# A change to a kernel

A Trainium2 kernel in Tile. Each change is traced through the code before it is run; then its result is given, and at the end why.

## The inputs

From the reference program:

~~~python
kernel_name = 'mk_conv_seq_d4_conv_nchw512_0ebaa5'
~~~

The reference program's inputs, by name, type and shape:

~~~text
x: float32 [8, 512, 32, 32]
L0_conv_gn_scale: float32 [512]
L0_conv_gn_bias: float32 [512]
L0_conv_qkv_w: float32 [1536, 512]
L0_conv_qkv_b: float32 [1536]
L0_conv_proj_w: float32 [512, 512]
L0_conv_proj_b: float32 [512]
L0_conv_inl_w: float32 [512, 512]
L0_conv_inl_b: float32 [512]
L1_conv_Wq: float32 [64, 512]
L1_conv_bq: float32 [64]
L1_conv_Wk: float32 [64, 512]
L1_conv_bk: float32 [64]
L1_conv_Wv: float32 [512, 512]
L1_conv_bv: float32 [512]
L2_conv_bias: float32 [512]
L2_conv_up_filter: float32 [12]
L2_conv_down_filter: float32 [12]
L3_conv_router_w: float32 [8, 512]
L3_conv_router_b: float32 [8]
L3_conv_w1: float32 [8, 128, 512, 1, 1]
L3_conv_w2: float32 [8, 128, 128, 3, 3]
L3_conv_w3: float32 [8, 512, 128, 1, 1]
L3_conv_g1: float32 [128]
L3_conv_b1: float32 [128]
L3_conv_m1: float32 [128]
L3_conv_v1: float32 [128]
L3_conv_g2: float32 [128]
L3_conv_b2: float32 [128]
L3_conv_m2: float32 [128]
L3_conv_v2: float32 [128]
L3_conv_g3: float32 [512]
L3_conv_b3: float32 [512]
L3_conv_m3: float32 [512]
L3_conv_v3: float32 [512]
~~~

## The kernel

This version passes the check below. Parts that the changes do not touch are left out, as marked.

~~~python
from contextlib import ExitStack, nullcontext
import concourse.bass as bass
import concourse.tile as tile
from concourse import mybir
from concourse.bass import ts
from concourse.masks import make_identity
from concourse._compat import with_exitstack
F32 = mybir.dt.float32
BF16 = mybir.dt.bfloat16
AF = mybir.ActivationFunctionType
ALU = mybir.AluOpType
AX = mybir.AxisListType
PSUM = bass.MemoryType.PSUM
DRAM = bass.MemoryType.DRAM
P = 128
B, C, H, W = 8, 512, 32, 32
S = H * W
CC = C // P
SC = S // P
HALF = 512
NH = 8
HD = C // NH
NE = 8
NTAP = 12
SQRT2 = 2.0 ** 0.5
UR, UC = 8, 16
IR, IC = 9, 14
OR, OC = 9, 14
EDGE = 3
NT = 8
QR = C // 2
WX = 2 * C + 9 * P
WU = 2 * C + 12 * P
PARTS = ("A11", "A12", "-A22", "S1", "S2", "S3", "S4")
BOUND = 1e20
def tile_conv_sequence(tc: tile.TileContext, a: dict, out: bass.AP):
    redo = tile_sequence(tc, a, out, False)
    with tc.If(redo > 0):
        tile_sequence(tc, a, out, True)
@with_exitstack
def tile_sequence(ctx: ExitStack, tc: tile.TileContext, a: dict, out: bass.AP, shifted: bool):
    nc = tc.nc
    run = "s" if shifted else "u"
    const = ctx.enter_context(tc.tile_pool(name=f"const_{run}", bufs=1))
    big = ctx.enter_context(tc.tile_pool(name=f"big_{run}", bufs=7))
    work = ctx.enter_context(tc.tile_pool(name=f"work_{run}", bufs=2))
    small = ctx.enter_context(tc.tile_pool(name=f"small_{run}", bufs=4))
    spill = ctx.enter_context(tc.tile_pool(name=f"spill_{run}", bufs=1, space=DRAM))
    ps_sc = ctx.enter_context(tc.tile_pool(name=f"ps_sc_{run}", bufs=2, space=PSUM))
    ps_tp = ctx.enter_context(tc.tile_pool(name=f"ps_tp_{run}", bufs=2, space=PSUM))
    ps_mm = ctx.enter_context(tc.tile_pool(name=f"ps_mm_{run}", bufs=2, space=PSUM))
    def big_tile(name, shape):
        return big.tile(shape, F32, tag="big", name=name)
    def bank(pool=None, name="mm"):
        pool = pool or ps_mm
        return pool.tile([P, HALF], F32, tag="bank", name=name)
    def tmp(name, n=HALF):
        if n == HALF:
            return work.tile([P, n], F32, tag="half", name=name, bufs=2)
        return work.tile([P, n], F32, tag="tmp", name=name, bufs=6)
    def sums(name):
        return work.tile([P, S], F32, tag="sums", name=name, bufs=2)
    def load_x(b):
        t = big_tile(f"x_{b}", [P, CC, S])
        for cc in range(CC):
            nc.sync.dma_start(t[:, cc, :], a["x"][b, ts(cc, P), :])
        return t
    x_next = load_x(0)
    ident = const.tile([P, P], F32, name="ident")
    make_identity(nc, ident)
    group_mean = const.tile([P, P], F32, name="group_mean")
# ... lines 72 to 74 left out
    eps = const.tile([P, 1], F32, name="eps")
    nc.vector.memset(eps, 1e-5)
    def load_const(key, pool=const):
        t = pool.tile(list(a[key].shape), F32, name=key, bufs=1)
        nc.gpsimd.dma_start(t, a[key])
        return t
    gn_scale, gn_bias = load_const("gn_scale"), load_const("gn_bias")
    qkv_b, inl_b, proj_b = load_const("qkv_b"), load_const("inl_b"), load_const("proj_b")
    ones = const.tile([P, P], F32, name="ones")
    nc.vector.memset(ones, 1.0)
    seen = const.tile([P, HALF], F32, name="seen")
    nc.vector.memset(seen, 0.0)
    NG = 2 * CC
    seen_sums = const.tile([P, B, 2 * NG], F32, name="seen_sums")
    nc.vector.memset(seen_sums, 0.0)
    v_row = const.tile([P, C], F32, name="v_row")
    qk1_b = const.tile([P, 1], F32, name="qk1_b")
    nc.gpsimd.dma_start(qk1_b[0:HD, :], a["bq"])
    nc.gpsimd.dma_start(qk1_b[HD:P, :], a["bk"])
    row_bias = const.tile([P, C], F32, name="row_bias")
    bias2 = tmp("bias2")
    up_op = const.tile([P, UR * UC], F32, name="up_op")
    up_left_op = const.tile([P, UR * UC], F32, name="up_left_op")
    dn_op = const.tile([P, OR * OC], F32, name="dn_op")
    up63_op = const.tile([P, P], F32, name="up63_op")
    nc.vector.memset(up63_op, 0.0)
    dn63_op = const.tile([P, 3 * W], F32, name="dn63_op")
    def layer2_constants():
        both = big_tile("setup", [P, 2, S])
        setup, apart = both[:, 0, :], both[:, 1, :]
        used = [0]
        def scratch(name, n):
            used[0] += n
            assert used[0] <= S, used
            return setup[:, used[0] - n : used[0]]
        counts = {
            "part": ([1, 1], 0, 1), "tap": ([1, NTAP], 0, 0),
            "first_in": ([IR, (P - 1) // IR], IR, 0), "first_up": ([UC, (P - 1) // UC], UC, 0),
            "first_in63": ([3, (P - 1) // 3], 3, 0),
# ... lines 114 to 118 left out
        for name, (pattern, base, per_partition) in counts.items():
            t = counts[name] = scratch(name, pattern[1])
            nc.gpsimd.iota(
                t, [pattern], base=base, channel_multiplier=per_partition,
                allow_small_or_imprecise_dtypes=True,
            )
        taps_up, taps_dn = scratch("taps_up", NTAP), scratch("taps_dn", NTAP)
# ... lines 126 to 128 left out
        def wide(t, n):
            return t.unsqueeze(1).to_broadcast([P, n, NTAP])
        def placed(name, idx, taps):
            n = idx.shape[1]
            t = scratch(f"placed_{name}", n)
            at = apart[:, 0 : n * NTAP].rearrange("p (n k) -> p n k", k=NTAP)
            nc.vector.tensor_tensor(
                at, idx.unsqueeze(2).to_broadcast([P, n, NTAP]), wide(tap, n), ALU.is_equal
            )
            nc.vector.tensor_tensor(at, at, wide(taps, n), ALU.mult)
            nc.vector.tensor_reduce(t, at, AX.X, ALU.add)
            return t
        tap, part = counts["tap"], counts["part"]
        def rows_of(name, width):
            row = scratch(f"row_{name}", 1)
            first = counts[f"first_{name}"]
            nc.vector.tensor_scalar(first, first, part, None, ALU.is_le)
            nc.vector.tensor_reduce(row, first, AX.X, ALU.add)
            col = scratch(f"col_{name}", 1)
            nc.vector.scalar_tensor_tensor(col, row, float(-width), part, ALU.mult, ALU.add)
            return row, col
        def tap_index(name, mul, by):
            t = counts[name]
            add = scratch(f"add_{name}", 1)
            nc.vector.tensor_scalar_mul(add, by, float(mul))
            nc.vector.tensor_scalar_add(t, t, add)
            return t
        def outer(op, rows, cols):
            nr, ncol = rows.shape[1], cols.shape[1]
            nc.vector.tensor_tensor(
                op.rearrange("p (r c) -> p r c", c=ncol),
                rows.unsqueeze(2).to_broadcast([P, nr, ncol]),
                cols.unsqueeze(1).to_broadcast([P, nr, ncol]),
                ALU.mult,
            )
        yield
# ... lines 165 to 172 left out
        indices |= {
            "ur63": tap_index("ur63", -2, in_r), "uc63": tap_index("uc63", -2, in_c),
            "dr63": counts["dr63"], "dc63": tap_index("dc63", -1, part),
        }
        yield
# ... lines 178 to 185 left out
                yield
            cols = placed(col, indices[col], taps)
            outer(op, rows[row], cols)
            yield
    ypad = [
        spill.tile([(H + 5) * W, C], F32, name=f"ypad_{run}_{i}", tag=f"ypad_{i}") for i in range(2)
    ]
    rim0 = tmp("rim0")
    nc.gpsimd.memset(rim0, 0.0)
    def late_loads():
        nc.sync.dma_start(v_row, a["v_b"].partition_broadcast(P))
        nc.sync.dma_start(row_bias, a["bv"].partition_broadcast(P))
        nc.sync.dma_start(bias2, a["bias"].partition_broadcast(P))
        for t in ypad:
            nc.sync.dma_start(t[0 : 3 * W], rim0[0 : 3 * W])
            nc.sync.dma_start(t[(H + 3) * W :], rim0[0 : 2 * W])
    pooled = const.tile([P, CC, B], F32, name="pooled")
    router_w = const.tile([P, CC, NE], F32, name="router_w")
    router_b = const.tile([P, NE], F32, name="router_b")
    rw = const.tile([P, B, NE], F32, name="rw")
    mixed = [spill.tile([P, WX], F32, name=f"mixed_{run}_{b}", tag=f"mixed_{b}") for b in range(B)]
    def pooled_mean(b):
        mean = small.tile([P, CC], F32, tag="mean", bufs=1, name=f"mean_{b}")
        nc.vector.tensor_scalar_mul(mean, pooled[:, :, b], 1.0 / S)
        return mean
    def route(b, mean):
        ps = bank(ps_tp, f"router_{b}")
        for cc in range(CC):
            nc.tensor.matmul(
                ps[:, 0:NE], mean[:, cc : cc + 1].to_broadcast([P, P]), router_w[:, cc, :],
                start=(cc == 0), stop=(cc == CC - 1),
            )
        nc.vector.tensor_add(rw[:, b, :], ps[:, 0:NE], router_b)
        nc.scalar.activation(rw[:, b, :], rw[:, b, :], AF.Sigmoid)
    def premix(b, halves=False):
        half, slots = NE // 2, 2 if halves else 3
        read = big_tile(f"experts_{b}", [P, 2, NE, QR])
        pieces = [(at, min(QR, WX - at)) for at in range(0, WX, QR)]
        views, made = {}, {}
        def load(i):
            at, n = pieces[i]
            slot = i % slots
            if slot < 2:
                views[i] = [read[:, slot, ts(h, half), 0:n] for h in range(2)]
                nc.sync.dma_start(read[:, slot, :, 0:n], a["experts"][:, :, at : at + n])
                return
            views[i] = [
                sums(f"experts_{b}_{i}_{h}").rearrange("p (e n) -> p e n", e=half)[:, :, 0:n]
                for h in range(2)
            ]
            for h in range(2):
                nc.sync.dma_start(views[i][h], a["experts"][:, ts(h, half), at : at + n])
        for i in range(slots):
            load(i)
        yield
        for i, (at, n) in enumerate(pieces):
            lo, hi = views.pop(i)
            def scaled(e):
                for h, t in enumerate((lo, hi)):
                    which = e + half * h
                    nc.scalar.activation(
                        t[:, e, :], t[:, e, :], AF.Copy, scale=rw[:, b, which : which + 1]
                    )
            def added(dst, x, y):
                nc.gpsimd.tensor_add(dst, x, y)
            if i % 2 == 0:
                acc = tmp(f"mix_{b}_{i}", S if halves else HALF)
            dst = acc[:, (i % 2) * QR : (i % 2) * QR + n]
            scaled(0)
            scaled(1)
            if halves:
                yield
            added(lo[:, 0:2, :], lo[:, 0:2, :], hi[:, 0:2, :])
            scaled(2)
            added(lo[:, 2, :], lo[:, 2, :], hi[:, 2, :])
            added(lo[:, 0, :], lo[:, 0, :], lo[:, 2, :])
            scaled(3)
            added(lo[:, 3, :], lo[:, 3, :], hi[:, 3, :])
            added(lo[:, 1, :], lo[:, 1, :], lo[:, 3, :])
            added(dst, lo[:, 0, :], lo[:, 1, :])
            if i % 2 == 1 or i == len(pieces) - 1:
                first = at + n - (i % 2 * QR + n)
                nc.gpsimd.dma_start(mixed[b][:, first : at + n], acc[:, 0 : at + n - first])
            if i + slots < len(pieces):
                load(i + slots)
            yield
    spilled = [spill.tile([C, S], F32, name=f"spill_{run}_{b}", tag=f"spill_{b}") for b in range(B)]
    def row_shifts(name, q, k, dst):
        neg_max = small.tile([P, SC], F32, tag="neg_max", name=f"neg_max_{name}")
        for ic in range(SC):
            ps = ps_sc.tile([P, S], F32, tag="scores", name=f"rows_{name}_{ic}")
            for h in range(2):
                nc.tensor.matmul(
                    ps[:, ts(h, HALF)], q[h][:, ts(ic, P)], k[h], start=True, stop=True
                )
            nc.vector.tensor_reduce(neg_max[:, ic : ic + 1], ps, AX.X, ALU.max, negate=True)
        ps = ps_sc.tile([P, S], F32, tag="scores", name=f"shift_{name}")
        for ic in range(SC):
            nc.tensor.transpose(ps[0:1, ts(ic, P)], neg_max[:, ic : ic + 1], ident)
        for d in dst:
            nc.vector.tensor_copy(d, ps[0:1, :])
    def scores_T(ps, k, q, shift):
        for r in range(2):
            nc.tensor.matmul(ps[r], k[r], q[r], start=True, stop=(shift is None))
        if shift is not None:
            for r in range(2):
                nc.tensor.matmul(
                    ps[r], ones[HD * r : HD * r + 1, :], shift[r], start=False, stop=True
                )
    def channel_stats(b, x):
        stats = sums(f"stats_{b}")[:, 0 : CC * 2 * 6].rearrange(
            "p (c h s) -> p c h s", c=CC, h=2
        )
        mv = small.tile([P, CC, 2], F32, tag="mv", bufs=2, name=f"mv_{b}")
        for cc in range(CC):
            for h in range(2):
                nc.vector.bn_stats(stats[:, cc, h, :], x[:, cc, ts(h, HALF)])
            nc.vector.bn_aggr(mv[:, cc, :], stats[:, cc, :, :].rearrange("p h s -> p (h s)"))
        return mv
    def norm_factors(b, mv):
        mean_c, var_c = mv[:, :, 0], mv[:, :, 1]
        ps = bank(ps_tp, f"gn_mean_{b}")
        nc.tensor.matmul(ps[:, 0:CC], group_mean, mean_c, start=True, stop=True)
        mean = small.tile([P, CC], F32, tag="gmean", bufs=2, name=f"gmean_{b}")
        nc.vector.tensor_copy(mean, ps[:, 0:CC])
        dev = small.tile([P, CC], F32, tag="gdev", bufs=2, name=f"gdev_{b}")
        nc.vector.tensor_sub(dev, mean_c, mean)
        nc.vector.tensor_mul(dev, dev, dev)
        nc.vector.tensor_add(dev, dev, var_c)
        ps = bank(ps_tp, f"gn_var_{b}")
        nc.tensor.matmul(ps[:, 0:CC], group_mean, dev, start=True, stop=True)
        mul = small.tile([P, CC], F32, tag="gmul", bufs=2, name=f"gmul_{b}")
        nc.scalar.activation(mul, ps[:, 0:CC], AF.Sqrt, bias=eps)
        nc.vector.reciprocal(mul, mul)
        nc.vector.tensor_mul(mul, mul, gn_scale)
        add = small.tile([P, CC], F32, tag="gadd", bufs=2, name=f"gadd_{b}")
        nc.vector.tensor_mul(add, mean, mul)
        nc.vector.tensor_sub(add, gn_bias, add)
        return mul, add
    def group_norm(b, x, mul, add):
        h = big_tile(f"h_{b}", [P, CC, S])
        for cc in range(CC):
            nc.vector.tensor_scalar(
                h[:, cc, :], x[:, cc, :], mul[:, cc : cc + 1], add[:, cc : cc + 1],
                ALU.mult, ALU.add,
            )
        return h
    def project(ps, w, col, src, sh):
        for cc in range(CC):
            nc.tensor.matmul(
                ps, w[:, cc, col : col + P], src[:, cc, ts(sh, HALF)],
                start=(cc == 0), stop=(cc == CC - 1),
            )
    stored = {
        key: spill.tile([P, len(PARTS), 2, QR], F32, name=f"stored_{run}_{key}", tag=f"w_{key}")
        for key in ("q", "k", "v", "inl", "proj", "v1")
    }
    def weight(key, b):
        if not b:
            return weight_sums(key, *weight_quarters(key, tmp(f"raw_{key}", S)))
        t = wpool.tile([P, len(PARTS), 2, QR], F32, tag="w", name=f"w_{key}_{b}", bufs=3)
        nc.sync.dma_start(t, stored[key])
        return t
    def weight_quarters(key, raw):
        t = wpool.tile([P, len(PARTS), 2, QR], F32, tag="w", name=f"w_{key}_0", bufs=3)
        src = a["qkv_wT"][:, "qkv".index(key) * C :] if key in "qkv" else a[key + "_wT"]
        raw = raw.rearrange("p (a cc o) -> p a cc o", a=2, o=QR)
        a21, a22 = raw[:, 0], raw[:, 1]
        for dst, i, j in ((t[:, 0], 0, 0), (t[:, 1], 0, 1), (a21, 1, 0), (a22, 1, 1)):
            nc.sync.dma_start(
                dst, src[j * QR : j * QR + QR, i * QR : i * QR + QR].rearrange(
                    "(cc p) o -> p cc o", p=P
                )
            )
        return t, a21, a22
    def weight_sums(key, t, a21, a22, held=None):
        if held is not None:
            for i in (3, 5, 2):
                nc.gpsimd.tensor_copy(t[:, i, 0, 0:1], held)
        nc.gpsimd.tensor_add(t[:, 3], a21, a22)
        nc.gpsimd.tensor_sub(t[:, 4], t[:, 3], t[:, 0])
        nc.gpsimd.tensor_sub(t[:, 5], t[:, 0], a21)
        nc.gpsimd.tensor_sub(t[:, 6], t[:, 1], t[:, 4])
        nc.gpsimd.tensor_scalar(t[:, 2], a22, -1.0, None, ALU.mult)
        nc.gpsimd.dma_start(stored[key], t)
        return t
    def first_sums(t, a21, a22, held):
        nc.vector.tensor_copy(t[:, 3, 0, 0:1], held)
        nc.vector.tensor_add(t[:, 3], a21, a22)
        nc.vector.tensor_sub(t[:, 4], t[:, 3], t[:, 0])
    def first_rest(t, a21, a22):
        nc.vector.tensor_copy(t[:, 5, 0, 0:1], t[:, 4, 0, 0:1])
        nc.vector.tensor_sub(t[:, 5], t[:, 0], a21)
        nc.scalar.mul(t[:, 2], a22, -1.0)
        nc.vector.tensor_sub(t[:, 6], t[:, 1], t[:, 4])
        nc.gpsimd.dma_start(stored["q"], t)
        return t
    def sum_tiles(name):
        made = big_tile(f"T_{name}", [P, 8, HALF])
        at = ((0, 1), (7, 2), (6, 3), (5, 4))
        return [[made[:, i, :] for i in pair] for pair in at]
    def quarter_sum(t, src, cc, which):
        b11, b12 = src[:, cc, 0:HALF], src[:, cc, HALF:S]
        b21, b22 = src[:, cc + 2, 0:HALF], src[:, cc + 2, HALF:S]
        operands = ((b12, b11), (b22, t[0][cc]), (b22, b12), (t[1][cc], b21))
        for i in which:
            nc.vector.tensor_sub(t[i][cc], *operands[i])
    def quarter_sums(name, src):
        t = sum_tiles(name)
        for cc in range(2):
            quarter_sum(t, src, cc, range(4))
        return t
    def product(name, wt, src, sums_of, made, rows=False, within=None):
        banks = {"A": [bank(name=f"{name}_A{u}") for u in range(2)]}
        for key in "XY":
            two = ps_sc.tile([P, S], F32, tag="scores", name=f"{name}_{key}")
# ... lines 402 to 408 left out
        for what, key, part, data in order:
# ... lines 410 to 434 left out
    def all_of(gen):
        for _ in gen:
            pass
    def pair_tmp(name):
        t = tmp(name, S)
        return [t[:, ts(u, HALF)] for u in range(2)]
    def channels(name, dst, bias):
        keep = {}
        def made(what, u, ps):
# ... lines 444 to 461 left out
    def positions(name, dst, row=None):
        keep = {}
        def made(what, u, ps):
            def at(half, cols):
                return dst[:, 4 * half + 2 * u : 4 * half + 2 * u + 2, ts(cols, QR)]
            def two(t):
                return t.rearrange("p (s o) -> p s o", o=QR)
            def wide(cols):
                return row[:, ts(cols, QR)].unsqueeze(1).to_broadcast([P, 2, QR])
            ps = two(ps)
            if what in ("P1", "U2", "U3") and u == 0:
                keep[what] = pair_tmp(f"{name}_{what}")
                if what == "P1" and row is not None:
                    keep["P1+"] = pair_tmp(f"{name}_{what}_hi")
            first = two(keep["P1"][u])
            second = first if row is None else two(keep["P1+"][u])
            if what == "P1":
                if row is None:
                    nc.scalar.copy(first, ps)
                else:
                    nc.vector.tensor_add(first, ps, wide(0))
                    nc.vector.tensor_add(second, ps, wide(1))
            elif what == "C11":
                if row is None:
                    nc.scalar.copy(at(0, 0), ps)
                else:
                    nc.vector.tensor_add(at(0, 0), ps, wide(0))
            elif what in ("U2", "U3"):
                nc.vector.tensor_add(two(keep[what][u]), ps, first if what == "U2" else second)
            else:
                to, term = {
                    "C22": (at(1, 1), two(keep["U3"][u])),
# ... lines 494 to 498 left out
    def inner_step(name, hf):
        keep = {}
        def step(t, c, half):
            dst = hf[:, c, ts(half, HALF)]
            nc.vector.scalar_tensor_tensor(dst, t, 0.1, dst, ALU.mult, ALU.add)
        def tanh(t, ps, c):
            nc.scalar.activation(t, ps, AF.Tanh, bias=inl_b[:, c : c + 1])
        def made(what, u, ps):
            if what in ("P1", "C11", "U2", "U3") and u == 0:
                keep[what] = pair_tmp(f"{name}_{what}")
            if what == "P1":
                nc.scalar.copy(keep["P1"][u], ps)
            elif what == "C11":
                tanh(keep["C11"][u], ps, u)
                step(keep["C11"][u], u, 0)
            elif what in ("U2", "U3"):
                nc.vector.tensor_add(keep[what][u], ps, keep["P1"][u])
            else:
                term, c = {"C22": ("U3", u + 2), "C21": ("P1", u + 2), "C12": ("U2", u)}[what]
                t = keep[term][u]
                nc.vector.tensor_add(t, ps, t)
                tanh(t, t, c)
                if what == "C21":
                    step(t, c, 0)
                elif what == "C12":
                    step(t, c, 1)
                    step(keep["U3"][u], u + 2, 1)
        return made
    def residual(name, x):
        keep = {}
        def made(what, u, ps):
# ... lines 530 to 541 left out
            if add is None:
                nc.vector.tensor_add(dst, ps, dst)
            else:
                nc.vector.scalar_tensor_tensor(dst, ps, add, dst, ALU.add, ALU.add)
            t = keep["P1"][u]
            if what == "U2":
                nc.vector.tensor_add(x12, x12, t)
            elif what == "U3":
                lower = x[:, u + 2, :].rearrange("p (h n) -> p h n", h=2)
                nc.vector.tensor_add(
                    lower, lower, t.unsqueeze(1).to_broadcast([P, 2, HALF])
                )
        return made
    def layer0(b, x, norm, w):
        h = group_norm(b, x, *norm)
        if b == 0:
            first_sums(*held["q"], h[:, CC - 1, 0:1])
        t = quarter_sums(f"h_{b}", h)
        if b == 0:
            w["q"] = first_rest(*held["q"])
            for key in "kv":
                w[key] = weight_sums(key, *held[key], t[3][1][:, 0:1])
        fixed = tc.manual_schedule(engines={mybir.EngineType.Activation, mybir.EngineType.SP}) if b else nullcontext()
        with fixed:
            q = big_tile(f"q_{b}", [P, CC, S])
            parts = product(f"q_{b}", w["q"], h, t, channels(f"q_{b}", q, qkv_b[:, 0:CC]))
            for _ in range(2):
                next(parts)
            mixing = iter(())
            if b:
                mixing = premix(b - 1)
                next(mixing)
                route(b - 1, pooled_mean(b - 1))
            for _ in range(2):
                next(mixing, None)
            all_of(parts)
            if b == 0:
                nc.vector.tensor_add(row_bias, row_bias, bias2)
            w["inl"] = weight("inl", b)
            k = big_tile(f"k_{b}", [P, CC, S])
            parts = product(
                f"k_{b}", w["k"], h, t, channels(f"k_{b}", k, qkv_b[:, CC : 2 * CC])
            )
            for _ in range(2):
                next(parts)
            early = small.tile([P, 1], F32, tag="early", bufs=1, name=f"early_{b}")
            tc.keep_in_program_order(nc.scalar.activation(early, eps, AF.Exp))
            for _ in range(3):
                next(mixing, None)
            all_of(parts)
            w["proj"] = weight("proj", b)
            for _ in range(2):
                next(mixing, None)
            v = big_tile(f"v_{b}", [P, SC, C])
            parts = product(f"v_{b}", w["v"], h, t, positions(f"v_{b}", v, v_row), rows=True)
            next(parts)
            all_of(mixing)
            all_of(parts)
            w["v1"] = weight("v1", b)
        hf = big_tile(f"hf_{b}", [P, CC, S])
        rows = [slice(HD * r, HD * r + HD) for r in range(2)]
        shifts = None
        if shifted:
            shifts = big_tile(f"shifts_{b}", [P, CC, S])
            for oc in range(CC):
# ... lines 607 to 614 left out
        def scores(t):
            g, jc = divmod(t, SC)
            oc, sh = groups[g]
            apart = t == 1
            if apart:
                ps = [bank(ps_tp, f"scores_{b}_{t}_{r}") for r in range(2)]
            else:
                pair = ps_sc.tile([P, S], F32, tag="scores", name=f"scores_{b}_{t}")
                ps = [pair[:, ts(r, HALF)] for r in range(2)]
            for r in range(2):
                for c in range(2):
                    nc.tensor.matmul(
                        ps[r][rows[c]],
                        k[rows[r], oc, jc * P + c * HD : jc * P + c * HD + HD],
                        q[rows[r], oc, ts(sh, HALF)],
                        start=True, stop=(shifts is None),
                    )
            if shifts is not None:
                for r in range(2):
                    for c in range(2):
                        nc.tensor.matmul(
                            ps[r][rows[c]], ones[HD * r : HD * r + 1, 0:HD],
                            shifts[HD * r : HD * r + 1, oc, ts(sh, HALF)],
                            start=False, stop=True,
                        )
            e = tmp(f"e_{b}_{t}", S)
            if apart:
                for r in range(2):
                    nc.scalar.activation(e[:, ts(r, HALF)], ps[r], AF.Exp, scale=HD ** -0.5)
            else:
                nc.scalar.activation(e, pair, AF.Exp, scale=HD ** -0.5)
            exps[t] = e
            if jc == 1:
                accs[g] = sums(f"acc_{b}_{g}")
                nc.vector.tensor_add(accs[g], exps[t - 1], e)
            elif 1 < jc < SC - 1:
                nc.vector.tensor_add(accs[g], accs[g], e)
            elif jc == SC - 1:
                nc.vector.scalar_tensor_tensor(
                    accs[g], accs[g], 1.0, e, ALU.mult, ALU.add,
                    accum_out=seen_sums[:, b, g : g + 1],
                )
        def weighted(t):
# ... lines 658 to 663 left out
            for r in range(2):
                for c in range(2):
                    nc.tensor.matmul(
                        avs[g][r][rows[c]], v[rows[r], jc, ts(2 * oc + c, HD)],
                        e[rows[r], ts(c, HALF)],
                        start=(jc == 0), stop=(jc == SC - 1),
                    )
            if jc == SC - 1:
                part = tmp(f"part_{b}_{g}", HALF)
                nc.scalar.copy(part, avs[g][0])
                nc.vector.tensor_add(hf[:, oc, ts(sh, HALF)], avs[g][1], part)
        def totalled(g):
            acc, ps = accs.pop(g), avs.pop(g)[0]
            for r in range(2):
                nc.tensor.matmul(
                    ps[rows[r]], ones[:, 0:HD], acc[:, ts(r, HALF)], start=True, stop=True
                )
            totals[g] = ps
            copies[g] = tmp(f"inv_{b}_{g}", HALF)
        def inverse(g, part):
            at = ts(part, QR)
            nc.vector.reciprocal(copies[g][:, at], totals[g][:, at])
        def scaled(g):
            oc, sh = groups[g]
            dst = hf[:, oc, ts(sh, HALF)]
            nc.vector.tensor_mul(dst, dst, copies[g])
        def copied(g):
            inv = copies.pop(g)
            nc.scalar.activation(
                inv, inv, AF.Copy, accum_out=seen_sums[:, b, NG + g : NG + g + 1]
            )
        def closing(g, at):
            if at == 0:
                totalled(g)
                inverse(g, 0)
            elif at == 1:
                inverse(g, 1)
            elif at == 2:
                scaled(g)
            elif at == 5:
                copied(g)
# ... lines 705 to 718 left out
            def last_total():
                quarter_sum(t_hf, hf, 0, (0, 1))
                for at in range(3):
                    closing(last_g, at)
                quarter_sum(t_hf, hf, 1, (0, 1))
                quarter_sum(t_hf, hf, 0, (2, 3))
                quarter_sum(t_hf, hf, 1, (2, 3))
# ... lines 726 to 748 left out
    def layer1(b, x, w, midway):
# ... lines 750 to 781 left out
        inv = small.tile([P, SC], F32, tag="inv1", bufs=2, name=f"inv1_{b}")
# ... lines 783 to 831 left out
        halo = Halo(b)
        def write(eng, ic, cols):
            eng.dma_start(ypad[b % 2][3 * W + P * ic : 3 * W + P * ic + P, cols], y[:, ic, cols])
        def written(what, u):
# ... lines 836 to 854 left out
    def weighted_rows(b, eT, v, inv, y, written):
# ... lines 856 to 863 left out
        def by_two(op, dst, one, two):
            for h in range(2):
                j = slice(2 * h, 2 * h + 2)
                op(dst[:, j], one[:, j], two[:, j])
        add, sub = nc.vector.tensor_add, nc.vector.tensor_sub
        banks = {"A": [bank(name=f"av1_{b}_A{u}") for u in range(2)]}
        for key in "XY":
            two = ps_sc.tile([P, S], F32, tag="scores", name=f"av1_{b}_{key}")
            banks[key] = [two[:, ts(u, HALF)] for u in range(2)]
        keep = {what: pair_tmp(f"av1_{b}_{what}") for what in ("P1", "U2", "W")}
        def scaled(src, ic, col):
            for i in range(2):
                dst = y[:, ic + i, ts(col, QR)]
                nc.vector.scalar_tensor_tensor(
                    dst, src[:, ts(i, QR)], inv[:, ic + i : ic + i + 1], dst, ALU.mult, ALU.add
                )
# ... lines 880 to 919 left out
    class Halo:
        def __init__(self, b):
            self.b, self.src, self.pairs = b, ypad[b % 2], {}
            self.last = work.tile([3 * W, C], F32, tag="halo63", name=f"halo63_{b}", bufs=1)
        def tile(self, t):
            if t // 2 not in self.pairs:
                self.pairs[t // 2] = big_tile(f"halo_{self.b}_{t // 2}", [P, 8, C])
            return self.pairs[t // 2][:, 4 * (t % 2) : 4 * (t % 2) + 4, :]
        def read(self, dst, row, col, nr, ncol):
            at = self.src[row * W + col]
            pixels = bass.AP(at.tensor, at.offset, [[C, ncol], [W * C, nr], [1, C]])
            nc.sync.dma_start(dst[0 : ncol * nr], pixels)
        def columns(self, c):
            if c == 0:
                return 0, IC - EDGE, up_left_op
            return 8 * c - 3, IC - EDGE * (c == 3), up_op
        def load(self, t):
            for c in range(4):
                at, n, _ = self.columns(c)
                self.read(self.tile(t)[:, c, :], 4 * t, at, IR, n)
        def load_last(self):
            self.read(self.last, H, 0, 3, W)
    def layer2(b, halo, freed=lambda t: None):
        up = []
        def leak(dst, ps, name):
            t = tmp(f"leak_{name}")[0 : dst.shape[0], :]
            nc.scalar.mul(t, ps, 0.2 * SQRT2)
            nc.vector.scalar_tensor_tensor(dst, ps, SQRT2, t, ALU.mult, ALU.max)
        def upsample(t):
# ... lines 949 to 951 left out
            for c in (0, 2):
# ... lines 953 to 955 left out
                else:
                    pair = ps_sc.tile([P, S], F32, tag="scores", name=f"up_{b}_{t}_{c}")
                    ps = [pair[:, ts(i, HALF)] for i in range(2)]
                for i in range(2):
                    _, n, op = halo.columns(c + i)
                    nc.tensor.matmul(
                        ps[i], op[0 : IR * n, :], halo.tile(t)[0 : IR * n, c + i, :],
# ... lines 963 to 967 left out
        def down_block(rows, cc, first, last, t, c, opens, closes):
            r0, r1 = max(4 * t - 3, 0), min(4 * t + 5, H - 1)
            c0, c1 = max(8 * c - 3, 0), min(8 * c + 10, W - 1)
            k = P - UC if t == 0 else P
            op = dn_op[0:k].rearrange("p (r c) -> p r c", c=OC)
            for s, part in enumerate(halves):
                nc.tensor.matmul(
                    rows[part, r0 - first : r1 + 1 - first, c0 : c1 + 1],
                    up[t][0:k, c, ts(2 * cc + s, HD)],
                    op[:, r0 - 4 * t + 3 : r1 + 4 - 4 * t, c0 - 8 * c + 3 : c1 + 4 - 8 * c],
                    start=opens, stop=closes, skip_group_check=True,
                )
# ... lines 980 to 994 left out
        def evicted(cc, ps, rows, first, ends):
            zr = z[:, cc, :].rearrange("p (h w) -> p h w", w=W)
            for s, part in enumerate(halves if ends else ()):
                nc.tensor.matmul(
                    ps[part, (29 - first) * W : (32 - first) * W],
                    up63[:, ts(2 * cc + s, HD)], dn63_op,
                    start=False, stop=True, skip_group_check=True,
                )
            if first == 0:
                nc.scalar.copy(zr[:, 0:14, :], rows[:, 0:14, :])
            elif first == 9:
                nc.vector.tensor_add(zr[:, 9:14, :], rows[:, 0:5, :], zr[:, 9:14, :])
                nc.vector.tensor_copy(zr[:, 14:22, :], rows[:, 5:13, :])
            else:
                nc.vector.tensor_add(zr[:, 17:22, :], rows[:, 0:5, :], zr[:, 17:22, :])
                nc.scalar.copy(zr[:, 22:32, :], rows[:, 5:15, :])
                nc.vector.tensor_reduce(pooled[:, cc, b : b + 1], z[:, cc, :], AX.X, ALU.add)
                if b + 1 < B:
                    nc.sync.dma_start(spilled[b][ts(cc, P), :], z[:, cc, :])
        with tc.manual_schedule(engines={mybir.EngineType.PE}):
            for t in range(3):
# ... lines 1016 to 1023 left out
            ps = bank(ps_tp, name=f"up_{b}_63")
            nc.tensor.matmul(ps, up63_op[0 : 3 * W, :], halo.last, start=True, stop=True)
            up63 = tmp(f"up63_{b}")
            leak(up63, ps, f"{b}_63")
# ... lines 1028 to 1030 left out
    with tc.tile_pool(name=f"weights_{run}", bufs=1) as wpool:
# ... lines 1032 to 1036 left out
        w["qk1"] = wpool.tile([P, CC, P], F32, name="w_qk1")
        for i, key in enumerate(("q1_wT", "k1_wT")):
            nc.sync.dma_start(
                w["qk1"][:, :, ts(i, HD)], a[key].rearrange("(cc p) o -> p cc o", p=P)
            )
        late_loads()
        nc.gpsimd.dma_start(router_w, a["router_wT"].rearrange("(cc p) e -> p cc e", p=P))
        nc.gpsimd.dma_start(router_b, a["router_b"].partition_broadcast(P))
        norm = norm_factors(0, channel_stats(0, x_next))
        for b in range(B):
# ... lines 1047 to 1051 left out
            def midway():
                if not last:
                    stats.append(channel_stats(b + 1, x_next))
# ... lines 1055 to 1058 left out
    pool3 = ctx.enter_context(tc.tile_pool(name=f"layer3_{run}", bufs=2))
    def load_z(b):
        t = big_tile(f"z3_{b}", [P, CC, S])
        for cc in range(CC):
            nc.sync.dma_start(t[:, cc, :], spilled[b][ts(cc, P), :])
        return t
    bn = []
    for i in (1, 2, 3):
        g, be, m, v = (load_const(f"{c}{i}", pool3) for c in "gbmv")
        nc.scalar.activation(v, v, AF.Sqrt, bias=eps)
        nc.vector.reciprocal(v, v)
        nc.vector.tensor_mul(g, g, v)
# ... lines 1071 to 1073 left out
    rim = pool3.tile([P, H + 2, W + 2], F32, bufs=1, name="rim")
    nc.gpsimd.memset(rim, 0.0)
    def load_weights(b):
        wt = pool3.tile([P, WU], F32, tag="weights", bufs=3, name=f"weights_{b}")
        u = wt[:, C : C + 12 * P].rearrange("p (y s o) -> p y s o", y=3, s=4)
        for dst, first, last in (
            (wt[:, 0:C], 0, C),
            (u[:, :, 0:3, :], C, C + 9 * P),
            (wt[:, C + 12 * P :], C + 9 * P, WX),
        ):
            src = mixed[b][:, first:last]
            if first == C:
                src = src.rearrange("p (y s o) -> p y s o", y=3, s=3)
            nc.sync.dma_start(dst, src)
        return wt
    def transform_weights(b):
        u = wts[b][:, C : C + 12 * P].rearrange("p (y s o) -> p y s o", y=3, s=4)
        g0, g1, g2, even = (u[:, :, i, :] for i in range(4))
        nc.scalar.mul(g1, g1, 0.5)
        nc.vector.tensor_add(even, g0, g2)
        nc.vector.scalar_tensor_tensor(even, even, 0.5, g1, ALU.mult, ALU.subtract)
        nc.vector.scalar_tensor_tensor(g1, g1, 2.0, even, ALU.mult, ALU.add)
    def out_of_bounds():
        within = tmp("within")
        nc.vector.tensor_scalar(within, seen, BOUND, None, ALU.is_le)
        count = small.tile([P, 1], F32, tag="count", name="count")
        nc.vector.tensor_reduce(count, within, AX.X, ALU.add)
        columns = seen_sums.rearrange("p b g -> p (b g)")
        nc.vector.tensor_scalar(columns, columns, BOUND, None, ALU.is_le)
        count0 = small.tile([P, 1], F32, tag="count0", name="count0")
        nc.vector.tensor_reduce(count0, columns, AX.X, ALU.add)
        nc.vector.tensor_add(count, count, count0)
        return count
    def counted(count):
        ps = bank(ps_tp, "within")
        nc.tensor.matmul(ps[0:1, 0:1], count, ones[:, 0:1], start=True, stop=True)
        redo = small.tile([P, 1], mybir.dt.int32, tag="redo", name="redo")
        nc.vector.tensor_scalar(redo[0:1, :], ps[0:1, 0:1], P * (HALF + B * 2 * NG) - 0.5, None, ALU.is_lt)
        return nc.values_load(redo[0:1, 0:1], min_val=0, max_val=1)
    def c1(b, g):
        ps = bank(ps_tp, name=f"c1_{b}_{g}")
        project(ps, wts[b][:, 0:C].rearrange("p (cc o) -> p cc o", o=P), 0, zs[b], g)
        nc.scalar.activation(
            rim[:, 1 + 16 * g : 17 + 16 * g, 1 : W + 1],
            ps.rearrange("p (h w) -> p h w", w=W),
            AF.Relu, bias=bn[0][1], scale=bn[0][0],
        )
    def spread(b):
        d = [rim[:, :, k : k + W - 1 : 2] for k in range(4)]
        t = pool3.tile([P, 4, (H + 2) * W // 2], F32, tag="spread", bufs=1, name=f"spread_{b}")
        to = [t[:, i, :].rearrange("p (h w) -> p h w", w=W // 2) for i in range(4)]
        nc.vector.tensor_add(to[1], d[1], d[2])
        nc.vector.tensor_sub(to[3], d[3], d[1])
        nc.vector.tensor_sub(to[2], d[2], d[1])
        nc.vector.tensor_sub(to[0], d[0], d[2])
        return t
    def c2(b, ps, i, start, stop):
        slot = (0, 1, 3, 2)[i]
        for ky in range(3):
            at = C + (4 * ky + slot) * P
            nc.tensor.matmul(
                ps, wts[b][:, at : at + P], spreads[b][:, i, 16 * ky : 16 * ky + HALF],
                start=(start and ky == 0), stop=(stop and ky == 2), skip_group_check=True,
            )
    def c3(b, h2):
        z = zs[b]
        banks = []
        for oc in range(CC):
            if oc == 2:
                banks.append([bank(ps_tp, f"c3_{b}_{oc}_{i}") for i in range(2)])
            else:
                pair = ps_sc.tile([P, S], F32, tag="scores", name=f"c3_{b}_{oc}")
                banks.append([pair[:, ts(i, HALF)] for i in range(2)])
                banks[oc].append(pair)
        def multiply(oc, i):
            at = C + 12 * P + oc * P
            nc.tensor.matmul(
                banks[oc][i], wts[b][:, at : at + P], h2[:, ts(i, HALF)], start=True, stop=True
            )
        def finish(oc):
            scale, bias = bn[2][0][:, oc : oc + 1], bn[2][1][:, oc : oc + 1]
            parts = 2 if b + 1 == B and oc == CC - 1 else 1
            n = S // parts
            for part in range(parts):
                dst = z[:, oc, ts(part, n)]
                apart = dst.rearrange("p (n i) -> p i n", i=2)
                if oc == 2:
                    for i in (1, 0):
                        nc.vector.scalar_tensor_tensor(
                            apart[:, i], banks[oc][i], scale, apart[:, i], ALU.mult, ALU.add
                        )
                else:
                    pair = banks[oc][2].rearrange("p (i n) -> p i n", i=2)
                    nc.vector.scalar_tensor_tensor(
                        apart, pair[:, :, ts(part, n // 2)], scale, apart, ALU.mult, ALU.add
                    )
                nc.scalar.activation(dst, dst, AF.Relu, bias=bias)
                nc.sync.dma_start(out[b, ts(oc, P), ts(part, n)], dst)
        for i in (1, 0):
            for oc in range(2):
                multiply(oc, i)
                if i == 0:
                    finish(oc)
        for oc in (2, 3):
            for i in (1, 0):
                multiply(oc, i)
            finish(oc)
    wts, zs, spreads = {}, {}, {}
    def freed(t):
        if t == 4:
            zs[0] = load_z(0)
            wts[0] = load_weights(0)
    zs[B - 1] = layer2(B - 1, halo, freed)
    redo = count = None
    engines = mybir.EngineType
    with tc.manual_schedule(engines={engines.PE, engines.DVE, engines.Activation}):
        for g in range(2):
            c1(0, g)
        mean = pooled_mean(B - 1)
        transform_weights(0)
        mixing = premix(B - 1, halves=True)
        next(mixing)
        route(B - 1, mean)
        spreads[0] = spread(0)
        for b in range(B):
            more = b + 1 < B
            if more:
                if b + 2 < B:
                    zs[b + 1] = load_z(b + 1)
                wts[b + 1] = load_weights(b + 1)
            main, odd = (bank(name=f"c2_{b}_{i}") for i in range(2))
            one, two = tmp(f"one_{b}"), tmp(f"two_{b}")
            h2 = tmp(f"h2_{b}", S)
            c2(b, main, 1, True, False)
            nc.scalar.copy(one, main)
            for _ in range(2):
                next(mixing, None)
            c2(b, odd, 3, True, True)
            c2(b, main, 2, False, False)
            nc.scalar.copy(two, main)
            nc.vector.scalar_tensor_tensor(one, one, 2.0, two, ALU.mult, ALU.subtract)
            nc.vector.tensor_add(one, odd, one)
            nc.scalar.activation(
                h2[:, ts(1, HALF)], one, AF.Relu, bias=bn[1][1], scale=bn[1][0]
            )
            if more:
                for g in range(2):
                    c1(b + 1, g)
                transform_weights(b + 1)
            c2(b, main, 0, False, True)
            nc.scalar.activation(
                h2[:, ts(0, HALF)], main, AF.Relu, bias=bn[1][1], scale=bn[1][0]
            )
            if more:
                spreads[b + 1] = spread(b + 1)
            next(mixing, None)
            c3(b, h2)
            if shifted:
                continue
            if b == 5:
                count = out_of_bounds()
            elif b == 6:
                redo = counted(count)
    return redo
def _layout(inp):
    import numpy as np
    def chunks(v):
        return v.reshape(-1, P).T
    def row(v):
        return v.reshape(-1)
    got = {
        "x": inp["x"].reshape(B, C, S),
        "gn_scale": chunks(inp["L0_conv_gn_scale"]),
        "gn_bias": chunks(inp["L0_conv_gn_bias"]),
        "qkv_wT": inp["L0_conv_qkv_w"].T,
        "qkv_b": chunks(inp["L0_conv_qkv_b"]),
        "v_b": row(inp["L0_conv_qkv_b"][2 * C :]),
        "proj_wT": inp["L0_conv_proj_w"].T,
        "proj_b": chunks(inp["L0_conv_proj_b"]),
        "inl_wT": inp["L0_conv_inl_w"].T,
        "inl_b": chunks(inp["L0_conv_inl_b"]),
        "q1_wT": inp["L1_conv_Wq"].T,
        "k1_wT": inp["L1_conv_Wk"].T,
        "v1_wT": inp["L1_conv_Wv"].T,
        "bq": inp["L1_conv_bq"].reshape(HD, 1),
        "bk": inp["L1_conv_bk"].reshape(HD, 1),
        "bv": row(inp["L1_conv_bv"]),
        "bias": row(inp["L2_conv_bias"]),
        "up_filter": row(inp["L2_conv_up_filter"]),
        "down_filter": row(inp["L2_conv_down_filter"]),
        "router_wT": inp["L3_conv_router_w"].T,
        "router_b": row(inp["L3_conv_router_b"]),
    }
    w1 = inp["L3_conv_w1"].reshape(NE, P, CC, P).transpose(3, 0, 2, 1).reshape(P, NE, C)
    w2 = inp["L3_conv_w2"].transpose(2, 0, 3, 4, 1).reshape(P, NE, 9 * P)
    w3 = inp["L3_conv_w3"].reshape(NE, C, P).transpose(2, 0, 1)
    got["experts"] = np.concatenate([w1, w2, w3], axis=2)
    for i in (1, 2, 3):
        for c in "gbmv":
            got[f"{c}{i}"] = chunks(inp[f"L3_conv_{c}{i}"])
    return {k: np.ascontiguousarray(v) for k, v in got.items()}
def kernel(**inputs):
# ... lines 1276 to 1282 left out
    for name, v in _layout({k: _np.asarray(v) for k, v in inputs.items()}).items():
        arrays[f"in_{name}_dram"] = v
        args[name] = nc.dram_tensor(
            f"in_{name}_dram", v.shape, _mybir.dt.from_np(v.dtype), kind="ExternalInput"
        ).ap()
    out = nc.dram_tensor("out_0_dram", (B, C, S), F32, kind="ExternalOutput").ap()
# ... lines 1289 to 1293 left out
~~~

## The check

Each version is built for the chip and then run in the instruction-level simulator with its race detector on. The run must end, and the outputs must be finite and agree with the reference within bounds. A version can fail by a data race, a semaphore race, a deadlock, NaN or inf, wrong values, a read of memory that it has not written, or a refusal by the build. The simulator fills memory that was never written with NaN and refuses most reads of bytes that still belong to an earlier tile. Tile gives a tile its slot at its first write; tiles of one tag take their slots in the order in which the code first writes them, while other ready work may be reordered; a deadlock over slots is found when the kernel is built.

## Change 1, to the kernel above

~~~diff
--- before.py
+++ after.py
@@ -204,18 +204,20 @@
     router_b = const.tile([P, NE], F32, name="router_b")
     rw = const.tile([P, B, NE], F32, name="rw")
     mixed = [spill.tile([P, WX], F32, name=f"mixed_{run}_{b}", tag=f"mixed_{b}") for b in range(B)]
-    def pooled_mean(b):
-        mean = small.tile([P, CC], F32, tag="mean", bufs=1, name=f"mean_{b}")
-        nc.vector.tensor_scalar_mul(mean, pooled[:, :, b], 1.0 / S)
-        return mean
-    def route(b, mean):
+    def router_sums(b):
+        parts = small.tile([P, CC, NE], F32, tag="parts", bufs=1, name=f"parts_{b}")
+        nc.vector.tensor_tensor(
+            parts, router_w, pooled[:, :, b].unsqueeze(2).to_broadcast([P, CC, NE]), ALU.mult
+        )
+        nc.vector.tensor_add(parts[:, 0:2, :], parts[:, 0:2, :], parts[:, 2:4, :])
+        nc.vector.tensor_add(parts[:, 0, :], parts[:, 0, :], parts[:, 1, :])
+        return parts[:, 0, :]
+    def route(b, parts):
         ps = bank(ps_tp, f"router_{b}")
-        for cc in range(CC):
-            nc.tensor.matmul(
-                ps[:, 0:NE], mean[:, cc : cc + 1].to_broadcast([P, P]), router_w[:, cc, :],
-                start=(cc == 0), stop=(cc == CC - 1),
-            )
-        nc.vector.tensor_add(rw[:, b, :], ps[:, 0:NE], router_b)
+        nc.tensor.matmul(ps[:, 0:NE], ones, parts, start=True, stop=True)
+        nc.vector.scalar_tensor_tensor(
+            rw[:, b, :], ps[:, 0:NE], 1.0 / S, router_b, ALU.mult, ALU.add
+        )
         nc.scalar.activation(rw[:, b, :], rw[:, b, :], AF.Sigmoid)
     def premix(b, halves=False):
         half, slots = NE // 2, 2 if halves else 3
@@ -571,7 +573,7 @@
             if b:
                 mixing = premix(b - 1)
                 next(mixing)
-                route(b - 1, pooled_mean(b - 1))
+                route(b - 1, router_sums(b - 1))
             for _ in range(2):
                 next(mixing, None)
             all_of(parts)
@@ -1104,12 +1106,12 @@
         nc.vector.tensor_reduce(count0, columns, AX.X, ALU.add)
         nc.vector.tensor_add(count, count, count0)
         return count
-    def counted(count):
+    def within_bound(count):
         ps = bank(ps_tp, "within")
         nc.tensor.matmul(ps[0:1, 0:1], count, ones[:, 0:1], start=True, stop=True)
         redo = small.tile([P, 1], mybir.dt.int32, tag="redo", name="redo")
         nc.vector.tensor_scalar(redo[0:1, :], ps[0:1, 0:1], P * (HALF + B * 2 * NG) - 0.5, None, ALU.is_lt)
-        return nc.values_load(redo[0:1, 0:1], min_val=0, max_val=1)
+        return redo
     def c1(b, g):
         ps = bank(ps_tp, name=f"c1_{b}_{g}")
         project(ps, wts[b][:, 0:C].rearrange("p (cc o) -> p cc o", o=P), 0, zs[b], g)
@@ -1145,62 +1147,68 @@
                 pair = ps_sc.tile([P, S], F32, tag="scores", name=f"c3_{b}_{oc}")
                 banks.append([pair[:, ts(i, HALF)] for i in range(2)])
                 banks[oc].append(pair)
-        def multiply(oc, i):
-            at = C + 12 * P + oc * P
+        def multiply(oc, i, part=0, parts=1):
+            at, n = C + 12 * P + oc * P, HALF // parts
             nc.tensor.matmul(
-                banks[oc][i], wts[b][:, at : at + P], h2[:, ts(i, HALF)], start=True, stop=True
-            )
-        def finish(oc):
+                banks[oc][i][:, ts(part, n)], wts[b][:, at : at + P],
+                h2[:, ts(i, HALF)][:, ts(part, n)], start=True, stop=True,
+            )
+        def finish(oc, part=0, parts=1):
             scale, bias = bn[2][0][:, oc : oc + 1], bn[2][1][:, oc : oc + 1]
-            parts = 2 if b + 1 == B and oc == CC - 1 else 1
             n = S // parts
-            for part in range(parts):
-                dst = z[:, oc, ts(part, n)]
-                apart = dst.rearrange("p (n i) -> p i n", i=2)
-                if oc == 2:
-                    for i in (1, 0):
-                        nc.vector.scalar_tensor_tensor(
-                            apart[:, i], banks[oc][i], scale, apart[:, i], ALU.mult, ALU.add
-                        )
-                else:
-                    pair = banks[oc][2].rearrange("p (i n) -> p i n", i=2)
+            dst = z[:, oc, ts(part, n)]
+            apart = dst.rearrange("p (n i) -> p i n", i=2)
+            if oc == 2:
+                for i in (1, 0):
                     nc.vector.scalar_tensor_tensor(
-                        apart, pair[:, :, ts(part, n // 2)], scale, apart, ALU.mult, ALU.add
+                        apart[:, i], banks[oc][i], scale, apart[:, i], ALU.mult, ALU.add
                     )
-                nc.scalar.activation(dst, dst, AF.Relu, bias=bias)
-                nc.sync.dma_start(out[b, ts(oc, P), ts(part, n)], dst)
+            else:
+                pair = banks[oc][2].rearrange("p (i n) -> p i n", i=2)
+                nc.vector.scalar_tensor_tensor(
+                    apart, pair[:, :, ts(part, n // 2)], scale, apart, ALU.mult, ALU.add
+                )
+            nc.scalar.activation(dst, dst, AF.Relu, bias=bias)
+            eng = nc.scalar if part else nc.sync
+            eng.dma_start(out[b, ts(oc, P), ts(part, n)], dst)
         for i in (1, 0):
             for oc in range(2):
                 multiply(oc, i)
                 if i == 0:
                     finish(oc)
         for oc in (2, 3):
-            for i in (1, 0):
-                multiply(oc, i)
-            finish(oc)
+            parts = 2 if b + 1 == B and oc == 3 else 1
+            for part in range(parts):
+                for i in (1, 0):
+                    multiply(oc, i, part, parts)
+                finish(oc, part, parts)
     wts, zs, spreads = {}, {}, {}
     def freed(t):
         if t == 4:
             zs[0] = load_z(0)
             wts[0] = load_weights(0)
+            wts[1] = load_weights(1)
+        elif t == 6:
+            zs[1] = load_z(1)
     zs[B - 1] = layer2(B - 1, halo, freed)
-    redo = count = None
+    redo = None
     engines = mybir.EngineType
     with tc.manual_schedule(engines={engines.PE, engines.DVE, engines.Activation}):
         for g in range(2):
             c1(0, g)
-        mean = pooled_mean(B - 1)
+        sums_last = router_sums(B - 1)
         transform_weights(0)
+        spreads[0] = spread(0)
+        c1(1, 0)
         mixing = premix(B - 1, halves=True)
         next(mixing)
-        route(B - 1, mean)
-        spreads[0] = spread(0)
+        route(B - 1, sums_last)
         for b in range(B):
             more = b + 1 < B
-            if more:
-                if b + 2 < B:
-                    zs[b + 1] = load_z(b + 1)
-                wts[b + 1] = load_weights(b + 1)
+            if b + 2 < B:
+                if b + 3 < B:
+                    zs[b + 2] = load_z(b + 2)
+                    wts[b + 2] = load_weights(b + 2)
             main, odd = (bank(name=f"c2_{b}_{i}") for i in range(2))
             one, two = tmp(f"one_{b}"), tmp(f"two_{b}")
             h2 = tmp(f"h2_{b}", S)
@@ -1217,7 +1225,7 @@
                 h2[:, ts(1, HALF)], one, AF.Relu, bias=bn[1][1], scale=bn[1][0]
             )
             if more:
-                for g in range(2):
+                for g in range(0 if b else 1, 2):
                     c1(b + 1, g)
                 transform_weights(b + 1)
             c2(b, main, 0, False, True)
@@ -1227,14 +1235,16 @@
             if more:
                 spreads[b + 1] = spread(b + 1)
             next(mixing, None)
+            if b + 3 == B:
+                wts[b + 2] = load_weights(b + 2)
             c3(b, h2)
             if shifted:
                 continue
-            if b == 5:
+            if b == 4:
                 count = out_of_bounds()
-            elif b == 6:
-                redo = counted(count)
-    return redo
+            elif b == 5:
+                redo = within_bound(count)
+    return None if shifted else nc.values_load(redo[0:1, 0:1], min_val=0, max_val=1)
 def _layout(inp):
     import numpy as np
     def chunks(v):
~~~

### Trace

1. Hunks in order.
   - Router: `pooled_mean` and four matmuls become `router_sums` (small tag `parts`, bufs=1, [P,4,8]), one matmul with `ones`, and a `scalar_tensor_tensor`.
   - layer0: the call site follows the rename.
   - `counted` becomes `within_bound`, which returns the tile; `values_load` moves to the final return.
   - `c3`: the last output chunk is split at the matmul as well, and its second store goes on `nc.scalar`.
   - `freed`: `wts[1]` at t=4, `zs[1]` at t=6 (tags `weights`, `big`).
   - Prologue: `spread(0)` and `c1(1, 0)` now come before `premix`/`route`.
   - Loop: z and weights are loaded two ahead, `wts[7]` separately, and the bound tests move to b=4 and b=5.

2. Router algebra. `parts[k,cc,e] = router_w[k,cc,e]*pooled[k,cc,b]`. The adds fold cc 2,3 into 0,1, then 1 into 0. The matmul gives `ps[m,e] = sum_k parts[k,e]` for every m, since `ones` is [P,P] of 1.0. Multiplying by `1.0 / S` and adding `router_b` gives the old value up to rounding. The product's operands are both [P,4,8]. The in-place adds have output equal to in0 at identical positions. Only `ps` is a PSUM input of the final op, so the Trainium skill's limit of one PSUM tensor input on VectorE is kept. `parts` is fp32 SBUF [P,8], a legal moving operand.

3. Who writes those bytes? `pooled[:, cc, b]` comes from `evicted` in layer2 for the same b. `router_w` comes from the gpsimd DMA before the batch loop, and `ones` from an early memset. In layer0, `router_sums(b - 1)` runs at b≥1, the same place as the old mean. `parts` has one slot: `parts_1` waits for the matmul of `parts_0`, which was issued long before.

4. Space. In bytes per partition, with small tiles rounded up to 32:
   - big 7*16384 = 114688
   - work 4096+24576+8192+2048 = 38912
   - weights 3*14336+2048 = 45056
   - const about 11424
   - small, with the new 128-byte `parts`, at most 1056 (the tags of both runs together)

   The sum is at most 211136 against about 208 KiB, leaving about 1,700. The growth is about 96 to 112 bytes. A few tiles in left-out lines may add to it, but the printed sum holds the growth many times over.
   In the layer3 phase: rim 4624, spread 8704, weights 3*10240 = 30720, and twelve small constants. That is about 44.4 KB, less than the closed weights pool's 45056, and it is unchanged.

5. Weight slots (`bufs=3`). `wts[0]` and `wts[1]` load at t=4 and `wts[2]` at b=0, filling three slots. At b=1 `wts[3]` takes the slot of `wts[0]`, whose last reader is c3(0), earlier in PE order. At b=4 `wts[6]` takes that of `wts[3]`, finished by c3(3). At b=5 the opening test `b + 3 < B` is 8<8, false; `wts[7]` loads before c3(5) into the slot of `wts[4]`, done at c3(4). No load waits for a later reader.

6. Is `mixed[7]` complete when `load_weights(7)` is traced? WX = 1024+1152 = 2176, so `range(0, 2176, 256)` gives nine pieces. With halves there is one opening yield and two per piece. The prologue's `next` takes the opening one. Each b takes three: two after the first c2 and one before c3. After the third at b=5, 18 have been taken, and 2*9 = 18. The 18th step runs the end of piece 8, where `i == len(pieces) - 1` issues the gpsimd store. `load_weights` stands just below that `next`, so it follows every write with no step to spare, and Tile records the DRAM dependence.

7. z indices. `zs[0]` is set at t=4, `zs[1]` at t=6, b=0..4 load 2..6, and `zs[7]` is layer2's result. c1(b+1) at b=0 needs 1, at b=3 needs 4 (loaded at b=2), at b=6 needs 7. All are present provided `freed(6)` is called. The calling lines in layer2 are left out; t=4 is already tested by passing code and the blocks run t=0..7.

8. Big slots after layer2: z_7, z3_0, z3_1, experts_7, z3_2 are five, and z3_3 at b=1 is six. By b=3 (z3_5) z3_0 to z3_2 have been stored and released. Seven suffice. Inside layer2, could z3_1 at t=6 precede a layer2 tile that needs its slot? The allocations of `up` and `z` are left out, so this cannot be counted. The printed halo pairs are `t // 2`, and by the name `freed` a pair goes free as t advances. This remains the open risk.

9. Rim order. c1(0,0) and c1(0,1) fill rim, spread(0) reads it, and only then does c1(1,0) overwrite rows 1 to 16. At b=0, `range(1, 2)` runs c1(1,1) and then spread(1). For b≥1 the range is 0..1. c1(1,0) uses `wts[1][:, 0:C]`, which `transform_weights` leaves alone. `spread` has one slot: spread(1) follows the last c2(0) reader.

10. Manual order across PE, DVE and ACT. The PE has c1(0), c1(1,0), route, c2. DVE has router_sums, transform, spread(0), then the route's add. ACT's relu of c1(1,0) waits for spread(0), which waits only for c1(0), the new sums and earlier work. The bank of `c1_1_0` reuses that of `c1_0_0`, drained by an earlier ACT instruction. No cycle closes.

11. c3 split at b=7, oc=3. n = 256. Part 0 matmuls write columns 0:256 of both banks; the DVE reads `pair[:, :, 0:256]`; part 1 matmuls write 256:512. PE write against DVE read in one bank would be a collision, but the read is traced first and Tile serializes same-bank accesses of two engines within one tile. Part 1's `start=True` clears the written bits of the whole bank, not the data, and no open group remains there. The destination is 512 columns viewed as [P,2,256], matching the old finish. The scalar queue is a legal HWDGE issuer, and the store follows its activation through a tracked dependence.

12. Bound tests. `seen` and `seen_sums` concern layers 0 and 1, complete before layer3. `within` takes a `half` slot between two_4 and one_5, and its reduce comes before one_5's use. `redo` is written at b=5, its tag has no other tile, and `small` is open at the return. The shifted run returns None before touching `redo[...]`. The unshifted run passes b=5, so it is never None there. `tc.If(redo > 0)` gets the same kind of value.

13. Weighing. The tight places close: the generator count by 18 = 2*9, the rim by the order of `spread(0)` before `c1(1, 0)`, and the shared bank by Tile's same-bank ordering. The riskiest new access is `load_weights(7)` reading `mixed[7]`, closed by the `next(mixing, None)` above it. What remains is the z3_1 slot inside layer2, which would be a deadlock at build. The forecast is a pass.

Verdict before the run: it passes the check (chance of passing: 80 in 100).

### Result

The version passed the check. It also gave the right result on a Trainium2 chip.

## Why change 1 passed

A near version produced NaN or inf:

~~~text
NonfiniteError: mixed_u_7_137 has 16384 nan elements, 11.11111111111111%
~~~

From that version to this one:

~~~diff
--- before.py
+++ after.py
@@ -33,5 +33,5 @@
 WU = 2 * C + 12 * P
 PARTS = ("A11", "A12", "-A22", "S1", "S2", "S3", "S4")
-BOUND = 1e-20
+BOUND = 1e20
 def tile_conv_sequence(tc: tile.TileContext, a: dict, out: bass.AP):
     redo = tile_sequence(tc, a, out, False)
@@ -1170,5 +1170,6 @@
                 )
             nc.scalar.activation(dst, dst, AF.Relu, bias=bias)
-            nc.sync.dma_start(out[b, ts(oc, P), ts(part, n)], dst)
+            eng = nc.scalar if part else nc.sync
+            eng.dma_start(out[b, ts(oc, P), ts(part, n)], dst)
         for i in (1, 0):
             for oc in range(2):
@@ -1208,5 +1209,5 @@
                 if b + 3 < B:
                     zs[b + 2] = load_z(b + 2)
-                wts[b + 2] = load_weights(b + 2)
+                    wts[b + 2] = load_weights(b + 2)
             main, odd = (bank(name=f"c2_{b}_{i}") for i in range(2))
             one, two = tmp(f"one_{b}"), tmp(f"two_{b}")
@@ -1235,4 +1236,6 @@
                 spreads[b + 1] = spread(b + 1)
             next(mixing, None)
+            if b + 3 == B:
+                wts[b + 2] = load_weights(b + 2)
             c3(b, h2)
             if shifted:
~~~

The easiest place to break was the early load of the last batch's weights. `mixed[7]` is filled by `premix(B - 1, halves=True)`: nine pieces, two steps each after the opening yield, three steps per trip. At the top of trip 5 only 15 steps are done. Pieces 0 to 5 (columns 0 to 1535) are stored, the pair 6 and 7 is stored at step 16, and piece 8 at step 18.

The near version called `load_weights(b + 2)` there for b=5. Its middle read covers columns 512 to 1663, that is 1152 by 128 elements. Columns 1536 to 1663 were unwritten: 128 by 128 = 16384 elements, and 128/1152 = 11.11%. Both figures match the message for `mixed_u_7_137`, whose name also marks the unshifted run.

This version keeps the top load under `if b + 3 < B` and issues the last one below the third `next(mixing, None)` under `if b + 3 == B`, when 18 steps are done. The deciding rule comes from the code and the message: in unrolled code without a manual dependency, as here, Tile makes a read wait only for writes already issued in the program. With the load placed after them, the wait exists.

The trace in hindsight. The forecast was right. Step 6 decided it: 9 pieces, 18 steps, load directly after the eighteenth. It is the same place that the near version broke, and step 13 named it as the riskiest access. Step 8 left open whether `z3_1` at t=6 could block a layer2 tile; the passing build settles that no slot deadlock arises. It rested on left-out allocations, and step 7 on the unprinted call of `freed`. Step 4's small margin is settled by the build too. The chip run reported here gave the right result, so the chip claim does not rest on the simulator.

To carry over. When a prefetch of a spilled buffer is moved earlier and a generator writes that buffer, count the generator's steps up to the new load and check that the last store is issued before it, especially for the final index.
